# A change to a kernel

A Trainium2 kernel in raw Bass. Each change is traced through the code before it is run; then its result is given, and at the end why.

## The inputs

From the reference program:

~~~python
kernel_name = 'mk_prb_d1_jaxref_r8_855086'
_drawn_inputs = setup_inputs
def setup_inputs(seed: int=0):
    np.random.seed(seed)
    _w = jnp.asarray
    def _L0_attn_setup():
        import jax, jax.numpy as jnp
        import numpy as np
        DIM = 128
        NUM_HEADS = 16
        key = jax.random.key(seed)
        k_x, k_qw, k_qb, k_pw, k_pb = jax.random.split(key, 5)
        x = jax.random.normal(k_x, (2, 256, DIM), dtype=jnp.float32)
        s = 1.0 / np.sqrt(DIM)
        qkv_w = jax.random.uniform(k_qw, (3 * DIM, DIM), minval=-s, maxval=s, dtype=jnp.float32)
        qkv_b = jax.random.uniform(k_qb, (3 * DIM,), minval=-s, maxval=s, dtype=jnp.float32)
        proj_w = jax.random.uniform(k_pw, (DIM, DIM), minval=-s, maxval=s, dtype=jnp.float32)
        proj_b = jax.random.uniform(k_pb, (DIM,), minval=-s, maxval=s, dtype=jnp.float32)
        return {'x': x, 'qkv_w': qkv_w, 'qkv_b': qkv_b, 'proj_w': proj_w, 'proj_b': proj_b}
    _L0_attn_in = _L0_attn_setup()
    def _L0_ffn_setup():
        import jax, jax.numpy as jnp
        import numpy as np
        B, T, D, H, E, TOPK = (2, 256, 128, 512, 8, 2)
        def sq_relu(x):
            return jnp.square(jax.nn.relu(x))
        key = jax.random.key(seed)
        ks = jax.random.split(key, 6)
        s = 0.02
        return {'x': jax.random.normal(ks[0], (B, T, D), dtype=jnp.float32), 'W_router': jax.random.normal(ks[1], (D, E), dtype=jnp.float32) * s, 'W_up': jax.random.normal(ks[2], (E, D, H), dtype=jnp.float32) * s, 'W_down': jax.random.normal(ks[3], (E, H, D), dtype=jnp.float32) * s, 'W_sh_up': jax.random.normal(ks[4], (D, H), dtype=jnp.float32) * s, 'W_sh_down': jax.random.normal(ks[5], (H, D), dtype=jnp.float32) * s}
    _L0_ffn_in = _L0_ffn_setup()
    _d = {'L0_attn_x': _L0_attn_in['x'], 'L0_attn_qkv_w': _L0_attn_in['qkv_w'], 'L0_attn_qkv_b': _L0_attn_in['qkv_b'], 'L0_attn_proj_w': _L0_attn_in['proj_w'], 'L0_attn_proj_b': _L0_attn_in['proj_b'], 'L0_ffn_W_router': _L0_ffn_in['W_router'], 'L0_ffn_W_up': _L0_ffn_in['W_up'], 'L0_ffn_W_down': _L0_ffn_in['W_down'], 'L0_ffn_W_sh_up': _L0_ffn_in['W_sh_up'], 'L0_ffn_W_sh_down': _L0_ffn_in['W_sh_down']}
    _x0 = _d['L0_attn_x']
    _d['L0_attn_x'] = jax.random.normal(jax.random.fold_in(jax.random.key(seed), 1), (16, 256, 128), dtype=_x0.dtype)
    del _x0
    return _d
def setup_inputs(seed=0):
    import zlib
    import numpy as np
    out = dict(_drawn_inputs(seed))
    spreads = {}
    factors = {'L0_ffn_W_router': 3.229, 'L0_ffn_W_up': 3.105, 'L0_ffn_W_down': 2.84}
    for name, (base, spread) in spreads.items():
        noise = np.random.default_rng([zlib.crc32(name.encode()), seed]).standard_normal(out[name].shape)
        drawn = base * np.exp(spread * noise) if base else spread * noise
        out[name] = jnp.asarray(drawn.astype(out[name].dtype))
    for name, factor in factors.items():
        out[name] = (out[name] * factor).astype(out[name].dtype)
    return out
~~~

## The kernel

This version passes the check below. Parts that the changes do not touch are left out, as marked.

~~~python
from contextlib import ExitStack
import concourse.bass as bass
from concourse import mybir
F32 = mybir.dt.float32
F32R = mybir.dt.float32r
I32 = mybir.dt.int32
ALU = mybir.AluOpType
ACT = mybir.ActivationFunctionType
AX_X = mybir.AxisListType.X
P = 128
B, T, D = 16, 256, 128
NH, HD = 16, 8
QUADS, LANES = 4, 4
TT = T // P
TILES = B * TT
E, H = 8, 512
# ... lines 17 to 20 left out
SLOTS = 8
VW = 32
ONE = 2 * HD
CHUNK = 4
# ... lines 25 to 29 left out
PAIRS = TILES + E - 1
NT = 2 * PAIRS
LATE = FFNS - 4
# ... lines 33 to 47 stand in the diff
            return ctx.enter_context(nc.sbuf_tensor(name, shape, dt))
        def bank(name, n=1):
            return ctx.enter_context(nc.psum_tensor(name, [P, 512 * n], F32))
        def sem(name):
            return ctx.enter_context(nc.semaphore(name))
# ... lines 53 to 69 left out
        bias = sb("bias", [P, 2])
# ... lines 71 to 74 left out
        chosen_rows = sb("chosen_rows", [P, 4, TILES])
# ... lines 76 to 81 left out
        block_down = sb("block_down", [1, PAIRS], I32)
# ... lines 83 to 97 stand in the diff
        k_bands = sb("k_bands", [P, BANDS, QUADS, T], F32R)
# ... lines 99 to 101 left out
        max_rows = sb("max_rows", [8, 2, T], F32R)
        out_raw = sb("out_raw", [P, 2, T])
        recips = sb("recips", [P, 2, 2 * TT * LANES])
# ... lines 105 to 113 stand in the diff
              for a in (gathered[:, 1].rearrange("p a d -> p (a d)"), relu_T[:]) for k in range(2)]
        hr = probs[:, 0:2].rearrange("p r (c m) -> p r c m", c=HC)
        ys = gathered[:, 0]
        def v_home(c):
# ... lines 118 to 122 left out
            else:
# ... lines 124 to 129 stand in the diff
            return down_w[:, LATE:].rearrange("p e c d -> p (e c d)")[:, k * w:k * w + w].rearrange("p (t e) -> p t e", e=E)
# ... lines 131 to 133 left out
        pbank = bank("pbank")
        wbank = bank("wbank")
        fbank = bank("fbank")
        s_half = [sbank[:, 512 * k:512 * k + 512] for k in range(2)]
        t_half = [tbank[:, 512 * k:512 * k + 512] for k in range(2)]
        tokens_loaded = [sem(f"tokens_loaded{c}") for c in range(5)]
# ... lines 140 to 158 left out
        rstd_ready = sem("rstd_ready")
# ... lines 160 to 172 left out
        selectors_ready = sem("selectors_ready")
        same_ready = sem("same_ready")
        later_ready = sem("later_ready")
        tile_sums_done = sem("tile_sums_done")
        tile_sums_kept = sem("tile_sums_kept")
        counts_kept = sem("counts_kept")
        chosen_ready = sem("chosen_ready")
# ... lines 180 to 189 left out
        block_squared = sem("block_squared")
# ... lines 191 to 197 stand in the diff
        resid_biased = sem("resid_biased")
        qk_projected = sem("qk_projected")
        qk_hi_ready = sem("qk_hi_ready")
# ... lines 201 to 205 left out
        relu_ready = sem("relu_ready")
        hidden0_ready = sem("hidden0_ready")
        hidden1_ready = sem("hidden1_ready")
        batch_projected = sem("batch_projected")
# ... lines 210 to 227 left out
        def wait(eng, s, n):
            if n > 0:
                eng.wait_ge(s, n)
# ... lines 231 to 252 left out
        def _(sp):
            xv = x.rearrange("b (t p) d -> p (b t) d", p=P)
            ov = out.rearrange("b (t p) d -> p (b t) d", p=P)
            def tokens(k, t0, t1):
                sp.dma_start(X[:, t0:t1, :], xv[:, t0:t1, :]).then_inc(tokens_loaded[k], 16)
            tokens(0, 0, 4)
            for k, (dst, src) in enumerate(((wst[:], wqkvT), (rows[0:1, 0:384], bqkv), (rows[0:1, 384:512], bproj),
                                            (wrouter[:], w_router))):
                sp.dma_start(dst, src).then_inc(weights_loaded[k], 16)
            tokens(1, 4, 12)
            tokens(2, 12, 20)
            sp.dma_start(rawsh, w_sup).then_inc(shared_up_loaded, 16)
            tokens(3, 20, 26)
            tokens(4, 26, 32)
            sp.dma_start(down_w[:, 0], w_sdown.rearrange("(c p) d -> p c d", p=P)).then_inc(shared_down_loaded, 16)
            rows_of = wprojT.rearrange("(n g q d) c -> n q g d c", n=2, g=2, q=LANES)
            for n in range(2):
                for q in range(LANES):
                    for g in range(2):
                        to = 64 * n + 16 * q + HD * g
                        sp.dma_start(wproj[to:to + HD], rows_of[n, q, g]).then_inc(weights_loaded[4], 16)
            sp.wait_ge(bands_set, 2)
            def residual(b):
                sp.dma_start(resid[:, b % 2, :].rearrange("p (t d) -> p t d", t=TT),
                             xv[:, b * TT:b * TT + TT, :]).then_inc(resid_loaded[b % 2], 16)
            def place(c, dst, src, part):
# ... lines 279 to 285 stand in the diff
                place(c, q_bands, part_hi[:, r, 0, :], 0)
                place(c, q_bands, part_hi[:, r, 0, :], 2)
                place(c, k_bands, part_hi[:, r, 1, :], 0)
                place(c, k_bands, part_hi[:, r, 1, :], 1)
                sp.wait_ge(qk_lo_ready, c + 1)
                place(c, q_bands, part_lo[:, r, 0, :], 1)
                place(c, k_bands, part_lo[:, r, 1, :], 2)
            def maxima(c, n):
                sp.wait_ge(max_rows_ready, 2 * c + n + 1)
                sp.dma_start(q_bands[TOP::32, c % BANDS, 2 * n:2 * n + 2, :].bitcast(F32),
                             max_rows[:, n, :].bitcast(F32)).then_inc(maxes_placed[n], 16)
            def store(c):
                sp.wait_ge(batch_final, c + 1)
                sp.dma_start(ov[:, c * TT:c * TT + TT, :], X[:, c * TT:c * TT + TT, :]).then_inc(stored, 16)
            def body(b):
# ... lines 301 to 304 left out
                if has_maxima(b):
                    maxima(b + 1, 0)
                    wait(sp, batch_added, b)
# ... lines 308 to 317 left out
            def routed():
                sp.wait_ge(scattered[0], 16 * TILES)
                sp.wait_ge(scattered[1], 16 * TILES)
# ... lines 321 to 348 left out
            for b in ITERATIONS:
                body(b)
                if b in (1, 2, 4, 5):
                    if b == 4:
                        sp.wait_ge(places_ready, 2)
                    for e in {1: range(2), 2: range(2, 4), 4: range(4, 6), 5: range(6, 8)}[b]:
                        sp.dma_start(down_w[:, e + 1], w_down[e].rearrange("(c p) d -> p c d", p=P)).then_inc(down_loaded, 16)
                if b == 6:
                    sp.wait_ge(v_ready, 7)
# ... lines 358 to 363 left out
            sp.wait_ge(stored, 16 * B)
        @block.gpsimd
        def _(pool):
            nc.gpsimd.memset(ident[:], 0.0).then_inc(ident_ready, 1)
            pool.wait_ge(ident_ready, 1)
            nc.gpsimd.affine_select(out=ident[:], in_=ident[:], compare_op=ALU.not_equal, fill=1.0, base=0,
                                    pattern=[[-1, P]], channel_multiplier=1).then_inc(ident_ready, 1)
            nc.gpsimd.memset(k_bands[:].bitcast(F32), 1.0).then_inc(bands_set, 1)
            nc.gpsimd.memset(v_ones[:], 0.0).then_inc(v_ones_set, 1)
# ... lines 373 to 381 stand in the diff
                nc.gpsimd.iota(block_index[:], pattern=[[1, PAIRS]], base=0, channel_multiplier=0,
                               allow_small_or_imprecise_dtypes=True).then_inc(selectors_ready, 1)
            def add_bias(b):
                pool.wait_ge(resid_loaded[b % 2], 16 * (b // 2 + 1))
                x2 = resid[:, b % 2, :].rearrange("p (t d) -> p t d", t=TT)
                nc.gpsimd.tensor_tensor(x2, x2, bias_rows[:, D:].unsqueeze(1).to_broadcast([P, TT, D]),
                                        ALU.add).then_inc(resid_biased, 1)
            def after_scores(b, j):
                pool.wait_ge(scores_T_done, b * SLOTS + j + 1)
            def dispatch(n):
# ... lines 392 to 395 left out
                pool.indirect_dma_start(
                    out=slots, out_offset=bass.IndirectOffsetOnAxis(ap=place_of[:, k, t:t + 1], axis=0),
# ... lines 398 to 409 stand in the diff
                nc.gpsimd.tensor_tensor(up_lo[:], src, up_hi[:].bitcast(F32), ALU.subtract).then_inc(up_lo_ready, 1)
            selectors()
            pool.wait_ge(same_ready, 1)
            for h in range(2):
# ... lines 414 to 425 stand in the diff
                                                  ALU.subtract, ALU.mult)
# ... lines 427 to 432 left out
            def place():
# ... lines 434 to 436 left out
                for k in range(2):
                    link(nc.gpsimd.tensor_tensor(work, spot, table(1 + k), ALU.mult))
                    link(nc.gpsimd.tensor_tensor(halves[:, :, 0:4], work[:, :, 0:4], work[:, :, 4:8], ALU.add))
                    link(nc.gpsimd.tensor_tensor(halves[:, :, 4:6], halves[:, :, 0:2], halves[:, :, 2:4], ALU.add))
# ... lines 441 to 446 stand in the diff
                nc.gpsimd.tensor_tensor(
# ... lines 448 to 450 left out
                    ALU.add).then_inc(v_ready, 1)
# ... lines 452 to 455 left out
            for b in range(B):
# ... lines 457 to 461 left out
                if b == ROUTED_AT + 1:
                    for r in range(2):
                        pool.wait_ge(result_stored[r], 16 * ((PAIRS + 1 - r) // 2))
# ... lines 465 to 471 stand in the diff
                            if k == 0:
                                after_scores(b, j)
                            dispatch(sent)
# ... lines 475 to 481 stand in the diff
                collect(n)
        @block.scalar
        def _(act):
            def high_part(c):
                act.wait_ge(chunk_turned, c + 1)
                nc.scalar.activation(xT_hi[:, 512 * c:512 * c + 512], t_half[c % 2], ACT.Copy).then_inc(xT_hi_ready, 1)
            def roots(k, t0, t1):
                act.wait_ge(variances_ready, k)
                nc.scalar.activation(norms[:, 1, t0:t1], norms[:, 0, t0:t1], ACT.Sqrt).then_inc(roots_ready, 1)
# ... lines 491 to 495 left out
            def prepare(c):
                if c == 1:
                    roots(2, CHUNK, 3 * CHUNK)
                    act.wait_ge(rstd_ready, 2)
# ... lines 500 to 510 stand in the diff
            act.wait_ge(bias_ready, 1)
# ... lines 512 to 520 left out
            def routing(b, j):
                if (b, j) == (0, 2):
                    act.wait_ge(v_kept, B)
                    for c0, c1, a in ((0, 7, block_w), (7, 10, block_relu), (10, B, v_late)):
                        n = (c1 - c0) * TT
                        a = a[:].rearrange("p r h -> p (r h)")[:, 0:n * (E + D)].rearrange("p (t w) -> p t w", t=n)
# ... lines 527 to 533 stand in the diff
            def keep_route(c):
                for h, b in enumerate((fbank, obank)):
# ... lines 536 to 548 stand in the diff
                nc.scalar.activation(out_raw[:, n], obank[:, n * T:n * T + T], ACT.Copy).then_inc(out_kept, 1)
            def keep_maxima(c, n):
                act.wait_ge(maxes_turned, 2 * c + n + 1)
                wait(act, maxes_placed[n], 16 * c)
                a = T * (1 - n)
                nc.scalar.activation(max_rows[:, n, :], wbank[0:8, a:a + T], ACT.Copy).then_inc(max_rows_ready, 1)
            def keep_attn_T(c, with_maxima):
# ... lines 556 to 558 left out
                wait(act, batch_projected, c)
# ... lines 560 to 578 stand in the diff
                    if A:
                        act.wait_ge(scores_T_done, b * SLOTS + j + 1)
                        wait(act, values_done, b * QUADS + j // 2 - 1)
                        nc.scalar.activation(probs[:, j % 4, :], tbank[:], ACT.Exp, scale=SCALE).then_inc(exps_ready, 1)
                    if j == 0 and A:
# ... lines 584 to 596 stand in the diff
                        keep_output(b, 0)
# ... lines 598 to 609 left out
            def step(p, i, c):
                if has(p + 1):
                    act.wait_ge(block_w_loaded[(c + 1) % 4], i * 16 + ((c + 1) // 4 + 1) * 16)
                    wait_any(block_up_done, p * 2)
                    nc.scalar.activation(block_hi[:, (c + 1) % 2, :], block_w[:, (c + 1) % 4, :], ACT.Copy).then_inc(block_hi_ready, 1)
                if has(p):
                    for k in range(2):
                        act.wait_ge(block_up_done, p * 2 + (k + 1))
                        wait_any(block_squared, p * 2 + (k - 1))
                        nc.scalar.activation(block_relu[:, k, :], (t_half, (wbank[:], fbank[:]))[c % 2][k], ACT.Relu).then_inc(block_relu_ready, 1)
                if has(p + 1):
                    act.wait_ge(pair_turned, p + 2)
                    nc.scalar.activation(pair_hi[:].rearrange("p k d -> p (k d)"), s_half[0][:, 0:2 * P],
                                         ACT.Copy).then_inc(pair_hi_ready, 1)
                if has(p - 1):
# ... lines 625 to 627 left out
                    nc.scalar.activation(ys[:, 2 * r:2 * r + 2, :].rearrange("p k d -> p (k d)"), pbank[:, 0:2 * D],
                                         ACT.Copy).then_inc(result_ready, 1)
# ... lines 630 to 636 left out
        def _(dve):
# ... lines 638 to 642 left out
            def statistics(t0, t1):
                for t in range(t0, t1):
                    nc.vector.bn_stats(stats[:, t, :], X[:, t, :]).then_inc(dve_link, 1)
                chain[0] += t1 - t0
                dve.wait_ge(dve_link, chain[0])
                for t in range(t0, t1):
                    nc.vector.bn_aggr(mean_var[:, t, :], stats[:, t, :]).then_inc(dve_link, 1)
                chain[0] += t1 - t0
                dve.wait_ge(dve_link, chain[0])
                nc.vector.tensor_scalar(norms[:, 0, t0:t1], mean_var[:, t0:t1, 1], EPS, None, ALU.add).then_inc(variances_ready, 1)
            def inverse_roots(k, t0, t1):
                dve.wait_ge(roots_ready, k)
                v, y, z, w = (norms[:, n, t0:t1] for n in range(4))
                link(nc.vector.reciprocal(z, y))
                link(nc.vector.tensor_tensor(w, z, z, ALU.mult))
                link(nc.vector.tensor_tensor(w, w, v, ALU.mult))
                link(nc.vector.tensor_scalar(w, w, -0.5, 1.5, ALU.mult, ALU.add))
                link(nc.vector.tensor_tensor(y, w, z, ALU.mult))
                nc.vector.scalar_tensor_tensor(out=z, in0=mean_var[:, t0:t1, 0], scalar=-1.0, in1=y, op0=ALU.mult,
                                               op1=ALU.mult).then_inc(rstd_ready, 1)
                dve.wait_ge(rstd_ready, k)
# ... lines 664 to 672 left out
                                        ALU.subtract).then_inc(xT_lo_ready, 1)
# ... lines 674 to 687 stand in the diff
            statistics(0, CHUNK)
# ... lines 689 to 707 left out
            nc.vector.tensor_copy(bias_rows[:], wbank[:, 128:384]).then_inc(bias_ready, 1)
# ... lines 709 to 714 left out
            nc.vector.tensor_reduce(same[:], ident[:].rearrange("p (k e) -> p e k", e=E), AX_X, ALU.add).then_inc(same_ready, 1)
            dve.wait_ge(tokens_loaded[1], 16)
# ... lines 717 to 721 left out
            def choose(j):
# ... lines 723 to 742 left out
                if j == 4:
                    link(nc.vector.scalar_tensor_tensor(out=rest, in0=table(1), scalar=-2.0, in1=p, op0=ALU.mult, op1=ALU.add))
                if j == 5:
# ... lines 746 to 752 stand in the diff
                    link(nc.vector.tensor_scalar(chosen_rows[:, 2, :], chosen_rows[:, 2, :], 1e-6, None, ALU.add))
                    link(nc.vector.reciprocal(chosen_rows[:, 3, :], chosen_rows[:, 2, :]))
                    for k in range(2):
                        link(nc.vector.tensor_tensor(chosen_rows[:, k, :], chosen_rows[:, k, :], chosen_rows[:, 3, :], ALU.mult))
            def place(j):
# ... lines 758 to 765 left out
                if j == 1:
# ... lines 767 to 770 left out
                    nc.vector.tensor_scalar(tile_counts[:, 4, 1:E], ends[:, 0:E - 1], float(2 * P), None, ALU.mult).then_inc(expert_starts_ready, 1)
# ... lines 772 to 774 left out
                if j >= 2:
                    for e in ((0, 1, 2), (3, 4), (5, 6))[j - 2]:
                        link(nc.vector.scalar_tensor_tensor(out=block_expert[:], in0=block_index[:], scalar=ends[0:1, e:e + 1],
                                                            in1=block_expert[:], op0=ALU.is_ge, op1=ALU.add))
                if j == 4:
# ... lines 780 to 786 stand in the diff
                        in1=part_hi[:, c % 2, qk, :].bitcast(F32), op0=ALU.add, op1=ALU.subtract)
                ins.then_inc(qk_lo_ready, 1)
            def row_maxima(c, j):
                g, pair = j // 2, j % 2
                dve.wait_ge(scores_done, c * SLOTS + j + 1)
                wait(dve, maxes_turned, 2 * (c - 1) + g // 2 + 1)
                nc.vector.tensor_reduce(maxes[:, g // 2, :, 2 * pair:2 * pair + 2, g % 2].rearrange("p t q -> p q t"),
                                        sbank[:].rearrange("p (q t k) -> p q t k", q=2, t=TT), AX_X, ALU.max,
                                        negate=True).then_inc(maxes_ready, 1)
# ... lines 796 to 802 stand in the diff
                dve.wait_ge(last_relu_ready, n + 1)
                nc.vector.tensor_tensor(o, o, o, ALU.mult).then_inc(last_squared, 1)
            def normalise(c, n):
                dve.wait_ge(out_turned, 2 * c + n + 1)
                wait(dve, attn_turned, c)
# ... lines 808 to 817 left out
            def add_batch(c):
                dve.wait_ge(batch_projected, c + 1)
# ... lines 820 to 822 left out
                if c < B - 1:
                    nc.vector.tensor_tensor(early[:, c, :] if c < EARLY else Xf[:, c * TT * D:(c + 1) * TT * D], fbank[:, 0:T],
                                            resid[:, c % 2, :], ALU.add).then_inc(batch_added, 1)
                else:
                    nc.vector.tensor_tensor(X[:, c * TT:c * TT + TT, :], sbank[:].rearrange("p (t w) -> p t w", t=TT)[:, :, 0:D],
# ... lines 828 to 843 stand in the diff
                F, A, N, Q = has_end(b), has_values(b), has_maxima(b), has_projections(b)
# ... lines 845 to 854 stand in the diff
                        place(PLACE[b, j])
                    if N:
                        row_maxima(b + 1, j)
                    if (b, j) in FINAL:
                        first_expert(FINAL[b, j])
                    if divmod(b * SLOTS + j - 1, SLOTS) in FINAL:
                        second_expert(FINAL[divmod(b * SLOTS + j - 1, SLOTS)])
                    if j == 2 and Q:
                        low_qk(b + 2)
                    if j == 3 and F:
                        normalise(b - 1, 1)
                    if j in (1, 2) and b == B - 1:
# ... lines 867 to 876 left out
            def step(p, i, c):
# ... lines 878 to 881 left out
                if has(p):
                    for k in range(2):
# ... lines 884 to 886 left out
                        nc.vector.tensor_tensor(hr[:, c % 2, 2 * k:2 * k + 2, :].rearrange("p c m -> p (c m)"), block_relu[:, k, :],
                                                block_relu[:, k, :], ALU.mult).then_inc(block_squared, 1)
# ... lines 889 to 903 left out
        def _(pe):
# ... lines 905 to 908 left out
            def transposed(c):
# ... lines 910 to 915 left out
                wait(pe, xT_lo_ready, c - 1)
# ... lines 917 to 919 left out
            def route(c):
                pe.wait_ge(wrouter_split, 1)
                pe.wait_ge(xT_lo_ready, c + 1)
                for h, b in enumerate((fbank, obank)):
                    wait(pe, v_kept, 2 * c + h - 1)
# ... lines 925 to 929 left out
            def fill(n, to=obank):
                for _ in range(n):
                    nc.tensor.matmul(to[:, 0:P], ident[:], ident[:], start=True, stop=True)
# ... lines 933 to 938 left out
            nc.tensor.matmul(wbank[:, 128:384], rows[0:1, 512:640], rows[0:1, 256:512],
                             start=True, stop=True).then_inc(bias_in_bank, 1)
            fill(6)
# ... lines 942 to 963 stand in the diff
                return xT_hi[:, cols], xT_lo[:, cols]
            def project(c):
                pe.wait_ge(xT_lo_ready, c // 2 + 1)
                wait(pe, qk_lo_ready, c)
                for qk in range(2):
                    ins = three(pbank[:, qk * T:qk * T + T], wqk_hi[:, qk, :], wqk_lo[:, qk, :], *tokens_T(c))
                ins.then_inc(qk_projected, 1)
            def up(c, n):
                if n == 0:
                    wait(pe, batch_added, c)
                    if c == 0:
                        pe.wait_ge(counts_kept, 1)
                else:
                    pe.wait_ge(relu_ready, 2 * c + 1)
# ... lines 978 to 981 left out
            def down_and_project(c, t):
                pe.wait_ge(hidden0_ready, c + 1)
                pe.wait_ge(hidden1_ready, c + 1)
# ... lines 985 to 989 left out
                if t == TT - 1:
                    ins.then_inc(batch_projected, 1)
            def last_up(n):
                pe.wait_ge(maxes_ready, B * SLOTS)
# ... lines 994 to 1039 left out
            def scores(b, j):
                N, A = has_maxima(b), has_values(b)
# ... lines 1042 to 1069 left out
            def body(b):
                F, A, N, Q = has_end(b), has_values(b), has_maxima(b), has_projections(b)
                for j in range(SLOTS):
# ... lines 1073 to 1079 left out
                    if j == 0:
                        if A:
                            wait(pe, attn_ready, 2 * b - 1)
# ... lines 1083 to 1087 left out
                        if b == B - 1:
                            last_up(0)
# ... lines 1090 to 1097 stand in the diff
                            up(b - 1, 0)
                        if b == B - 1:
# ... lines 1100 to 1109 left out
                    if j == 3:
                        if F and A:
# ... lines 1112 to 1117 stand in the diff
                        if N:
# ... lines 1119 to 1129 left out
                    if j == 6 and A:
# ... lines 1131 to 1134 left out
                        turn(b, 0)
# ... lines 1136 to 1144 stand in the diff
                        route(ROUTE[b, j])
# ... lines 1146 to 1178 left out
            def routed():
                pe.wait_ge(maxes_ready, (ROUTED_AT + 2) * SLOTS)
# ... lines 1181 to 1195 left out
def kernel(L0_attn_x, L0_attn_qkv_w, L0_attn_qkv_b, L0_attn_proj_w, L0_attn_proj_b, L0_ffn_W_router,
# ... lines 1197 to 1211 left out
    results = nc.dram_tensor("results", (NT * P, D), F32, kind="Internal").ap()
    build(nc, *args, slots, results, out)
    return run_bass_kernel_spmd(nc, [arrays], core_ids=[0]).results[0]["out_0"]
~~~

## The check

Each version is built for the chip and then run in the instruction-level simulator with its race detector on. The run must end, and the outputs must be finite and agree with the reference within bounds. A version can fail by a data race, a semaphore race, a deadlock, NaN or inf, wrong values, a read of memory that it has not written, or a refusal by the build. The simulator fills memory that was never written with NaN and refuses most reads of bytes that still belong to an earlier tile.

## Change 1, to the kernel above

~~~diff
--- before.py
+++ after.py
@@ -33,15 +33,17 @@
 ROUTED_AT = 8
 TURN = {(-2, 3): 1, (-2, 5): 2, (-1, 0): 3, (-1, 2): 4, (-1, 4): 5, (-1, 6): 6, (-1, 7): 7}
 ROUTE = {(-2, 2): 0, (-1, 1): 1, (-1, 3): 2, (-1, 4): 3, (-1, 5): 4, (-1, 7): 5, (0, 0): 6, (0, 1): 7}
-STATISTICS = (-2, 7)
 CHOOSE = {(0, 3): (0, 1), (0, 4): (2,), (0, 5): (3,), (0, 6): (4,), (0, 7): (5,), (1, 0): (6,), (3, 0): (7,)}
 PLACE = {(1, 2): 0, (1, 3): 1, (2, 2): 2, (3, 2): 3, (4, 2): 4}
+PROJECT = {(c - 2, 1) if c < 3 else (c - 3, 3): c for c in range(B)}
 FIRST = (1, 6)
 SHARE = (2, 1, 1, 1, 1, 1, 1, 1)
 EARLY = 1
-FINAL = {(ROUTED_AT + 1 + (c + 1) // 2, 0 if c % 2 else 5): c for c in range(B - 1)}
+GATHER = [(b, j) for b in range(ROUTED_AT + 1, B) for j in (0, 1, 2, 3, 3, 4, 5, 6, 7)]
+FINAL = {divmod(max(b * SLOTS + j + 3, (c + 2) * SLOTS), SLOTS): c for c, (b, j) in enumerate(GATHER[3::4])}
+RING = 3
 WIDE = 256
-FILL = {(-2, 3): 22, (-1, 0): 16, (0, 3): 3, (0, 4): 3, (0, 5): 3, (0, 6): 2, (0, 7): 4}
+FILL = {(-2, 3): 22, (-1, 0): 16}
 def build(nc, x, wqkvT, bqkv, wprojT, bproj, w_router, w_up, w_down, w_sup, w_sdown, slots, results, out):
     with ExitStack() as ctx:
         def sb(name, shape, dt=F32):
@@ -83,15 +85,11 @@
         place_of = sb("place_of", [P, 2, TILES], I32)
         pair_hi = sb("pair_hi", [P, 2, P], F32R)
         pair_lo = sb("pair_lo", [P, 2, P], F32R)
-        gathered = sb("gathered", [P, 2, 2 * TT, D])
+        gathered = sb("gathered", [P, RING, 2 * TT, D])
         resid = sb("resid", [P, 2, TT * D])
         early = sb("early", [P, EARLY, TT * D])
-        later = sb("later", [P, 2, TILES * E], F32R)
+        later = sb("later", [P, 2, TILES * E])
         same = sb("same", [P, E])
-        same_once = sb("same_once", [P, E], F32R)
-        sel = sb("sel", [P, 2, P], F32R)
-        chosen = sb("chosen", [P, TILES, E], F32R)
-        tile_sums = sb("tile_sums", [P, 2, P], F32R)
         part_hi = sb("part_hi", [P, 2, 2, T], F32R)
         part_lo = sb("part_lo", [P, 2, 2, T], F32R)
         q_bands = sb("q_bands", [P, BANDS, QUADS, T], F32R)
@@ -105,9 +103,11 @@
         attn = sb("attn", [P, TT, D])
         attn_T = sb("attn_T", [P, T])
         relu_T = sb("relu_T", [P, 2 * T])
+        relu_T1 = sb("relu_T1", [P, 2 * T])
         hidden_T = sb("hidden_T", [P, HC, T])
         v_late = sb("v_late", [P, B - 10, TT * (E + D)])
         rows = probs[0:1].rearrange("p a b -> p (a b)")
+        sel = gathered[:, 0, 0:2, :]
         rawsh = out_raw[:].rearrange("p n t -> p (n t)")
         wst = gathered[:, 1].rearrange("p a d -> p (a d)")[:, 0:3 * D]
         xs = [a.rearrange("p (k d) -> p k d", d=D)[:, 2 * k:2 * k + 2]
@@ -124,6 +124,7 @@
                 a = v_late[:, c - 10, :]
             return a.rearrange("p (t w) -> p t w", t=TT)
         last_hidden = block_w[:].rearrange("p r (c m) -> p (r c) m", m=T)[:, 0:HC]
+        tile_sums = gathered[:, 0, 2:4, :]
         counts = down_w[:, LATE:].rearrange("p e c d -> p (e c d)")[:, 6 * TILES * E:7 * TILES * E + E]
         def table(k):
             w = TILES * E
@@ -191,7 +192,7 @@
         pair_down_done = sem("pair_down_done")
         result_ready = sem("result_ready")
         result_stored = [sem("result_stored0"), sem("result_stored1")]
-        rows_gathered = [sem("rows_gathered0"), sem("rows_gathered1")]
+        rows_gathered = [sem(f"rows_gathered{c}") for c in range(RING)]
         batch_final = sem("batch_final")
         first_expert_added = sem("first_expert_added")
         resid_loaded = [sem("resid_loaded0"), sem("resid_loaded1")]
@@ -279,7 +280,7 @@
                 sp.dma_start(dst[part::4, c % BANDS, :, :].bitcast(F32), src.bitcast(F32)).then_inc(bands_placed[c % 2], 16)
             def bands(c):
                 r = c % 2
-                sp.wait_ge(qk_hi_ready, c + 1)
+                sp.wait_ge(qk_hi_ready, 2 * c + 2)
                 if c == 1:
                     sp.wait_ge(slots_zeroed, 32)
                 wait(sp, scores_T_done, (c - BANDS + 1) * SLOTS)
@@ -373,9 +374,9 @@
             pool.wait_ge(v_ones_set, 1)
             nc.gpsimd.memset(v_ones[:].rearrange("p r t (h c) -> p (r t h) c", c=VW)[:, :, ONE:ONE + 1], 1.0).then_inc(v_ones_set, 1)
             def selectors():
-                nc.gpsimd.memset(sel[:].bitcast(F32), 1.0).then_inc(selectors_ready, 1)
+                nc.gpsimd.memset(sel, 1.0).then_inc(selectors_ready, 1)
                 pool.wait_ge(selectors_ready, 1)
-                nc.gpsimd.affine_select(out=sel[:, 0, :], in_=sel[:, 0, :].bitcast(F32), compare_op=ALU.is_gt, fill=0.0, base=0,
+                nc.gpsimd.affine_select(out=sel[:, 0, :], in_=sel[:, 0, :], compare_op=ALU.is_gt, fill=0.0, base=0,
                                         pattern=[[1, P]], channel_multiplier=-1).then_inc(selectors_ready, 1)
                 nc.gpsimd.iota(tile_starts[:], pattern=[[2 * P, TILES]], base=0, channel_multiplier=0,
                                allow_small_or_imprecise_dtypes=True).then_inc(selectors_ready, 1)
@@ -398,12 +399,12 @@
                     in_=X[:, t, :], in_offset=None).then_inc(scattered[r], 16)
             def collect(n):
                 c, k, t = n // 4, n // 2 % 2, n % 2
-                if n % 4 == 0 and c >= 2:
-                    pool.wait_ge(batch_final, c - 1)
+                if n % 4 == 0 and c >= RING:
+                    pool.wait_ge(batch_final, c - RING + 1)
                 pool.indirect_dma_start(
-                    out=gathered[:, c % 2, k * TT + t, :], out_offset=None, in_=results,
+                    out=gathered[:, c % RING, k * TT + t, :], out_offset=None, in_=results,
                     in_offset=bass.IndirectOffsetOnAxis(ap=place_of[:, k, c * TT + t:c * TT + t + 1], axis=0),
-                ).then_inc(rows_gathered[c % 2], 16)
+                ).then_inc(rows_gathered[c % RING], 16)
             def split(src):
                 nc.gpsimd.tensor_copy(up_hi[:], src).then_inc(up_hi_ready, 1)
                 pool.wait_ge(up_hi_ready, 1)
@@ -414,12 +415,11 @@
                 nc.gpsimd.tensor_copy(later[:, h, 0:TILES * E].rearrange("p (t e) -> p t e", e=E),
                                       same[:].unsqueeze(1).to_broadcast([P, TILES, E])).then_inc(later_ready, 1)
                 pool.wait_ge(later_ready, 2 * h + 1)
-                nc.gpsimd.affine_select(out=later[:, h, 0:TILES * E], in_=later[:, h, 0:TILES * E].bitcast(F32), compare_op=ALU.is_gt, fill=0.0,
+                nc.gpsimd.affine_select(out=later[:, h, 0:TILES * E], in_=later[:, h, 0:TILES * E], compare_op=ALU.is_gt, fill=0.0,
                                         base=-P * h, pattern=[[1, TILES * E]], channel_multiplier=-1).then_inc(later_ready, 1)
-            nc.gpsimd.tensor_copy(same_once[:], same[:]).then_inc(later_ready, 1)
             pool.wait_ge(shared_up_loaded, 16)
             split(rawsh)
-            pool.wait_ge(rstd_ready, 4)
+            pool.wait_ge(rstd_ready, 3)
             for c in range(CHUNKS - POOLED, CHUNKS):
                 for t in range(CHUNK * c, CHUNK * c + CHUNK):
                     ins = nc.gpsimd.tensor_scalar(X[:, t, :], X[:, t, :], mean_var[:, t, 0:1], norms[:, 1, t:t + 1],
@@ -441,6 +441,11 @@
                     link(nc.gpsimd.tensor_tensor(spots, halves[:, :, 4:5], halves[:, :, 5:6], ALU.add))
                     nc.gpsimd.tensor_copy(place_of[:, k, :], chosen_rows[:, 2, :]).then_inc(places_ready, 1)
                     pool.wait_ge(places_ready, k + 1)
+            def hidden0(c):
+                pool.wait_ge(relu_ready, 2 * c + 1)
+                wait(pool, batch_projected, c)
+                nc.gpsimd.tensor_tensor(hidden_T[:, 0:2, :].rearrange("p c m -> p (c m)"), relu_T[:], relu_T[:],
+                                        ALU.mult).then_inc(hidden0_ready, 1)
             def keep_values(c):
                 pool.wait_ge(v_kept, c + 1)
                 wait(pool, values_done, (c - 1) * QUADS)
@@ -465,7 +470,9 @@
                 for j in range(SLOTS):
                     if j == 2 and b + 1 < B:
                         keep_values(b + 1)
-                    if b > 1 and j == 3:
+                    if j == 3 and b > 0:
+                        hidden0(b - 1)
+                    if j == 5 and b > 1:
                         add_bias(b)
                     for k in range(SHARE[j]):
                         if FIRST <= (b, j) < (ROUTED_AT + 1, 0) and sent < 2 * TILES:
@@ -475,7 +482,7 @@
                             sent += 1
                     if b > ROUTED_AT:
                         after_scores(b, j)
-                        for _ in range(2 if j == 3 else 1):
+                        for _ in range(GATHER.count((b, j))):
                             collect(fetched)
                             fetched += 1
             for n in range(fetched, 4 * B):
@@ -500,11 +507,10 @@
                     standardise(1)
                     standardise(2)
                 if c == 3:
-                    roots(3, 3 * CHUNK, 5 * CHUNK)
+                    roots(3, 3 * CHUNK, TILES)
                     act.wait_ge(rstd_ready, 3)
                     standardise(3)
                     standardise(4)
-                    roots(4, 5 * CHUNK, TILES)
                 high_part(c)
             roots(1, 0, CHUNK)
             high_part(0)
@@ -527,7 +533,7 @@
                         nc.scalar.activation(table(0)[:, c0 * TT:c1 * TT, :], a[:, :, 0:E], ACT.Exp, scale=-1.0).then_inc(exp_logits_ready, 1)
                 if (b, j) == (1, 0):
                     act.wait_ge(tile_sums_done, 1)
-                    nc.scalar.activation(tile_sums[:].rearrange("p h d -> p (h d)"), fbank[:, 0:2 * P], ACT.Copy).then_inc(tile_sums_kept, 1)
+                    nc.scalar.activation(tile_sums.rearrange("p h d -> p (h d)"), fbank[:, 0:2 * P], ACT.Copy).then_inc(tile_sums_kept, 1)
                 if (b, j) == (1, 1):
                     act.wait_ge(counted, 1)
                     nc.scalar.activation(counts, fbank[:, 0:TILES * E + E], ACT.Copy).then_inc(counts_kept, 1)
@@ -536,13 +542,11 @@
                     act.wait_ge(logits_ready, 2 * c + h + 1)
                     nc.scalar.activation(v_home(2 * c + h), b[:].rearrange("p (t w) -> p t w", t=TT)[:, :, 0:E + D],
                                          ACT.Copy).then_inc(v_kept, 1)
-            def high_qk(c):
+            def high_qk(c, qk):
                 act.wait_ge(qk_projected, c + 1)
                 wait(act, bands_placed[c % 2], 96 * (c // 2))
-                for qk in range(2):
-                    ins = nc.scalar.activation(part_hi[:, c % 2, qk, :], pbank[:, qk * T:qk * T + T], ACT.Identity,
-                                               bias=bias[:, qk:qk + 1])
-                ins.then_inc(qk_hi_ready, 1)
+                nc.scalar.activation(part_hi[:, c % 2, qk, :], pbank[:, qk * T:qk * T + T], ACT.Identity,
+                                     bias=bias[:, qk:qk + 1]).then_inc(qk_hi_ready, 1)
             def keep_output(c, n):
                 act.wait_ge(values_done, c * QUADS + 2 * n + 2)
                 wait(act, out_turned, 2 * (c - 1) + n + 1)
@@ -560,19 +564,12 @@
                 nc.scalar.activation(attn_T[:], wbank[:, 0:T], ACT.Copy).then_inc(attn_T_ready, 1)
             def relu(c, n):
                 act.wait_ge(up_done, 2 * c + n + 1)
-                if n == 0:
-                    wait(act, hidden1_ready, c)
-                else:
-                    act.wait_ge(hidden0_ready, c + 1)
-                nc.scalar.activation(relu_T[:], fbank[:], ACT.Relu).then_inc(relu_ready, 1)
+                wait(act, (hidden0_ready, hidden1_ready)[n], c)
+                nc.scalar.activation((relu_T, relu_T1)[n][:], fbank[:], ACT.Relu).then_inc(relu_ready, 1)
             def last_relu(n):
                 act.wait_ge(last_up_done, n + 1)
                 nc.scalar.activation(last_hidden[:, 2 * n:2 * n + 2, :].rearrange("p c m -> p (c m)"), s_half[n],
                                      ACT.Relu).then_inc(last_relu_ready, 1)
-            def square(c):
-                act.wait_ge(relu_ready, 2 * c + 1)
-                wait(act, batch_projected, c)
-                nc.scalar.activation(hidden_T[:, 0:2, :].rearrange("p c m -> p (c m)"), relu_T[:], ACT.Square).then_inc(hidden0_ready, 1)
             def body(b):
                 F, A, N, Q = has_end(b), has_values(b), has_maxima(b), has_projections(b)
                 for j in range(SLOTS):
@@ -584,13 +581,15 @@
                         keep_maxima(b, 1)
                     if j == 1 and F:
                         keep_output(b - 1, 1)
-                    if j == 1 and Q:
-                        high_qk(b + 2)
+                    if (b, j) in PROJECT and j == 1:
+                        for qk in range(2):
+                            high_qk(PROJECT[b, j], qk)
+                    if j in (5, 6) and (b, 3) in PROJECT:
+                        high_qk(PROJECT[b, 3], j - 5)
                     if j in (0, 1) and b == B - 1:
                         last_relu(j)
                     if j == 2 and F and A:
                         relu(b - 1, 0)
-                        square(b - 1)
                     if j == 3 and F and A:
                         relu(b - 1, 1)
                     if j == 5 and A:
@@ -674,14 +673,13 @@
             def prepare(c):
                 if c == 1:
                     inverse_roots(2, CHUNK, 3 * CHUNK)
-                    dve.wait_ge(tokens_loaded[2], 16)
-                    statistics(3 * CHUNK, 5 * CHUNK)
+                    for k in range(2, 5):
+                        dve.wait_ge(tokens_loaded[k], 16)
+                    statistics(3 * CHUNK, TILES)
                 else:
                     low_part(c - 1)
                 if c == 2:
-                    inverse_roots(3, 3 * CHUNK, 5 * CHUNK)
-                if c == 4:
-                    inverse_roots(4, 5 * CHUNK, TILES)
+                    inverse_roots(3, 3 * CHUNK, TILES)
             nc.vector.memset(rows[0:1, 512:1024], 1.0)
             nc.vector.memset(q_bands[:].bitcast(F32), 0.0).then_inc(bands_set, 1)
             dve.wait_ge(tokens_loaded[0], 16)
@@ -746,7 +744,7 @@
                     best(1, rest)
                 if j == 6:
                     first(1)
-                    nc.vector.tensor_tensor(chosen[:], table(1), table(2), ALU.add).then_inc(chosen_ready, 1)
+                    nc.vector.tensor_tensor(table(5), table(1), table(2), ALU.add).then_inc(chosen_ready, 1)
                 if j == 7:
                     dve.wait_ge(places_ready, 2)
                     link(nc.vector.tensor_tensor(chosen_rows[:, 2, :], chosen_rows[:, 0, :], chosen_rows[:, 1, :], ALU.add))
@@ -780,7 +778,7 @@
                     nc.vector.tensor_scalar(block_down[:], block_expert[:], 1.0, float(H), ALU.add, ALU.mult).then_inc(block_expert_ready, 1)
                     nc.vector.tensor_scalar(block_up[:], block_expert[:], float(P), None, ALU.mult).then_inc(block_expert_ready, 1)
             def low_qk(c):
-                dve.wait_ge(qk_hi_ready, c + 1)
+                dve.wait_ge(qk_hi_ready, 2 * c + 2)
                 for qk in range(2):
                     ins = nc.vector.scalar_tensor_tensor(
                         out=part_lo[:, c % 2, qk, :], in0=pbank[:, qk * T:qk * T + T], scalar=bias[:, qk:qk + 1],
@@ -796,7 +794,7 @@
             def hidden1(c):
                 dve.wait_ge(relu_ready, 2 * c + 2)
                 wait(dve, batch_projected, c)
-                nc.vector.tensor_tensor(hidden_T[:, 2:4, :].rearrange("p c m -> p (c m)"), relu_T[:], relu_T[:],
+                nc.vector.tensor_tensor(hidden_T[:, 2:4, :].rearrange("p c m -> p (c m)"), relu_T1[:], relu_T1[:],
                                         ALU.mult).then_inc(hidden1_ready, 1)
             def last_squares(n):
                 o = last_hidden[:, 2 * n:2 * n + 2, :].rearrange("p c m -> p (c m)")
@@ -828,16 +826,16 @@
                                             resid[:, c % 2, :].rearrange("p (t d) -> p t d", t=TT), ALU.add).then_inc(batch_added, 1)
             def first_expert(c):
                 dve.wait_ge(batch_added, c + 1)
-                dve.wait_ge(rows_gathered[c % 2], (c // 2 + 1) * 64)
+                dve.wait_ge(rows_gathered[c % RING], (c // RING + 1) * 64)
                 for t in range(TT):
                     o = X[:, c * TT + t, :]
-                    nc.vector.scalar_tensor_tensor(out=o, in0=gathered[:, c % 2, t, :], scalar=chosen_rows[:, 0, c * TT + t:c * TT + t + 1],
+                    nc.vector.scalar_tensor_tensor(out=o, in0=gathered[:, c % RING, t, :], scalar=chosen_rows[:, 0, c * TT + t:c * TT + t + 1],
                                                    in1=early[:, c, t * D:t * D + D] if c < EARLY else o, op0=ALU.mult, op1=ALU.add).then_inc(first_expert_added, 1)
             def second_expert(c):
                 dve.wait_ge(first_expert_added, (c + 1) * TT)
                 for t in range(TT):
                     o = X[:, c * TT + t, :]
-                    ins = nc.vector.scalar_tensor_tensor(out=o, in0=gathered[:, c % 2, TT + t, :], scalar=chosen_rows[:, 1, c * TT + t:c * TT + t + 1],
+                    ins = nc.vector.scalar_tensor_tensor(out=o, in0=gathered[:, c % RING, TT + t, :], scalar=chosen_rows[:, 1, c * TT + t:c * TT + t + 1],
                                                          in1=o, op0=ALU.mult, op1=ALU.add)
                 ins.then_inc(batch_final, 1)
             def body(b):
@@ -845,10 +843,6 @@
                 for j in range(SLOTS):
                     if (b, j) in TURN:
                         prepare(TURN[b, j])
-                    if (b, j) == STATISTICS:
-                        for k in range(3, 5):
-                            dve.wait_ge(tokens_loaded[k], 16)
-                        statistics(5 * CHUNK, TILES)
                     for k in CHOOSE.get((b, j), ()):
                         choose(k)
                     if (b, j) in PLACE:
@@ -942,22 +936,22 @@
             transposed(0)
             fill(7)
             pe.wait_ge(wqk_split, 1)
-            all_chosen = chosen[:].rearrange("p t e -> p (t e)")
+            chosen = table(5).rearrange("p t e -> p (t e)")
             def sum_tiles():
                 pe.wait_ge(chosen_ready, 1)
                 pe.wait_ge(selectors_ready, 4)
                 for h in range(2):
-                    ins = nc.tensor.matmul(fbank[:, h * P:h * P + P], all_chosen[:, h * P:h * P + P], sel[:, 1, :], start=True, stop=True)
+                    ins = nc.tensor.matmul(fbank[:, h * P:h * P + P], chosen[:, h * P:h * P + P], sel[:, 1, :], start=True, stop=True)
                 ins.then_inc(tile_sums_done, 1)
             def count():
                 pe.wait_ge(tile_sums_kept, 1)
-                pe.wait_ge(later_ready, 5)
+                pe.wait_ge(later_ready, 4)
                 n = TILES * E
-                nc.tensor.matmul(fbank[:, 0:n], sel[:, 0, :], all_chosen, start=True, stop=False)
+                nc.tensor.matmul(fbank[:, 0:n], sel[:, 0, :], chosen, start=True, stop=False)
                 for h in range(2):
                     nc.tensor.matmul(fbank[:, 0:n], tile_sums[:, h, :], later[:, h, 0:n], start=False, stop=h == 1)
                 for h in range(2):
-                    ins = nc.tensor.matmul(fbank[:, n:n + E], tile_sums[:, h, :], same_once[:], start=h == 0, stop=h == 1)
+                    ins = nc.tensor.matmul(fbank[:, n:n + E], tile_sums[:, h, :], same[:], start=h == 0, stop=h == 1)
                 ins.then_inc(counted, 1)
             def tokens_T(c):
                 cols = slice(c * T, c * T + T)
@@ -1090,8 +1084,8 @@
                         if b == 1:
                             sum_tiles()
                     if j == 1:
-                        if Q:
-                            project(b + 2)
+                        if (b, j) in PROJECT:
+                            project(PROJECT[b, j])
                         if b == 1:
                             count()
                         if F and A:
@@ -1112,6 +1106,8 @@
                             up(b - 1, 1)
                         if b == B - 1:
                             last_down(0)
+                        if (b, j) in PROJECT:
+                            project(PROJECT[b, j])
                     if j == 4:
                         if F:
                             turn_attn(b - 1)
@@ -1136,9 +1132,9 @@
                         values(b, 2)
                     if j == 7 and F and A:
                         down_and_project(b - 1, 1)
-                    if b < 0 and (b, j) in FILL:
+                    if (b, j) in FILL:
                         pe.wait_ge(bias_ready, 1)
-                    fill(FILL.get((b, j), 0), wbank if b < 0 else fbank)
+                        fill(FILL[b, j], wbank)
                     if (b, j) in TURN:
                         transposed(TURN[b, j])
                     if (b, j) in ROUTE:
~~~

### Trace

1. The hunks, in order.
- Constants: `STATISTICS` goes. `PROJECT`, `GATHER` and `RING = 3` arrive, `FINAL` is recomputed and `FILL` shrinks.
- Buffers: `gathered` gets 3 slots and `relu_T1` is added. `later` becomes F32, `same_once` goes. `sel` and `tile_sums` alias `gathered[:, 0]`, and `chosen` becomes `table(5)`.
- Semaphores: there are three `rows_gathered`. `qk_hi_ready` now counts 2 per batch, waited as `2 * c + 2` by SP and DVE.
- Pool: F32 selectors, `later_ready` loses one increment, `rstd_ready` 3, `collect` uses the ring, new `hidden0`, `add_bias` at j 5.
- Act: one `roots(3, ...)` up to TILES, `high_qk(c, qk)` is split, `relu` writes two buffers, `square` goes.
- DVE: statistics are merged, `hidden1` reads `relu_T1`, the expert adds use the ring.
- PE: F32 matmuls in `sum_tiles` and `count`, `project(PROJECT[b, j])` at j 1 or j 3, the `FILL` fills only on `wbank`.

2. Statistics. Does every `variances_ready`, `roots_ready` and `rstd_ready` value still arrive? The ranges are 0:4, 4:12 and 12:32, giving three increments each. Act's `roots(3)` waits 3 and Pool waits `rstd_ready` 3. DVE `prepare(2)` waits `roots_ready` 3, issued in Act's `prepare(3)`, as the old third root was. The token DMAs on SP are issued before its `bands_set` wait, so the printed waits close.

3. Selectors. `sel` takes rows 0:2 and `tile_sums` rows 2:4 of `gathered[:, 0]`, each row 128 floats, so they are disjoint. The other user, `ys`, belongs to the routed phase, and `collect` starts at b 9. `count()` runs at (1,1). Both operands of every matmul in `sum_tiles` and `count` are now F32. `later_ready` gets 2 per half, so 4, matching `wait_ge(later_ready, 4)`. Whether `table(5)` is scratch for `best` or `first` stands in omitted lines; `counts` starts at table 6, so that neighbour is disjoint.

4. Gather ring. GATHER has 7 * 9 = 63 entries; `[3::4]` gives 15, c 0 to 14.
- c=0: entry 3 is (9,3), 75+3 = 78, so (9,6).
- c=1: entry 7 is (9,6), 78+3 = 81, so (10,1).
- c=13: entry 55 is (15,1), giving 124, so (15,4).
- c=14: entry 59 is (15,4), giving 127, raised to 128, so (16,0), where the old map also put it.

`collect(12)` (c=3) reuses slot 0 and waits `batch_final` 1, produced at (9,7) on DVE, before its Pool turn at (10,3). The wait `(c // RING + 1) * 64` is 128 for c=3, and c=3's DMAs cannot start until c=0 has been consumed. The ring closes.

5. Hidden halves. Pool `hidden0(c)` waits `relu_ready` 2c+1 and `batch_projected` c, reads SBUF only and increments `hidden0_ready`. `relu(c, 0)` waits `hidden0_ready` c before rewriting `relu_T`; `relu(c, 1)` waits `hidden1_ready` c before rewriting `relu_T1`. PE waits on both halves. For b=9, Pool waits for the routed results first and then reaches (9,3), while Act writes `relu_T` for batch 8 at (9,2), after routed. This closes.

6. Projection order. `PROJECT`: c=0 at (-2,1), 1 at (-1,1), 2 at (0,1), 3 at (0,3), 4 at (1,3), through 15 at (12,3). Act handles c=3 at (0,5) and (0,6). DVE's `low_qk(b + 2)` at j 2 is unchanged, so `low_qk(3)` runs at (1,2). `project(c)` waits `qk_lo_ready` c: for c=4 at (1,3), `low_qk(3)` at (1,2) has to finish. `high_qk(4)` waits `bands_placed[0]` 96, batches 0 and 2 sharing that semaphore, with 96 * (4 // 2) = 192 being the actual value needed.

7. Correction to step 6: for c=4 the threshold is 192, bands 0 and 2 complete. `bands(2)` needs `qk_lo_ready` 3, from DVE (0,2), so Act at (1,5) finds it reachable. `part_hi` is thus safe from overwrite.

8. `pbank` now stays live from `project(c)` at (c-3,3) until `low_qk(c)` at (c-2,2), across a body boundary. Does anything else write it in between? The routed phase does use it: Act's step copies `pbank[:, 0:2 * D]` into `ys` and increments `result_ready`. Those 256 columns are the q half of the projection, `pbank[:, 0:T]`, since T = 256 = 2 * D. The pair results must be put there by PE.

9. When does that phase run? PE's `routed()` begins with `pe.wait_ge(maxes_ready, (ROUTED_AT + 2) * SLOTS)`, which is 80. `row_maxima(b + 1, j)` gives 8 per body, so 80 is reached when DVE has done `row_maxima(9, 7)` in (8,7). The phase is therefore after (8,7). Before it, `project(11)` ran at (8,3) and Act took the high parts at (8,5) and (8,6).

10. Could DVE's `low_qk(11)` slip in before the phase? It stands at (9,2), behind `row_maxima(10, 0)`, which waits `scores_done` 81. PE signals that in body 9, behind its routed matmuls; the Trainium skill's TensorE page says matmuls complete in program order. So the read comes after every pair result was written, and it is ordered, which makes it no race. In the old order `project(11)` at (9,1) came after the phase, with `low_qk(11)` at (9,2).

11. What results? `low_qk(11)` computes `pbank + bias - part_hi`. In the q half `pbank` now holds the last pair's down result y, so q_lo = y + bias - q_hi. The bands add q_hi·k_hi, q_lo·k_hi and q_hi·k_lo, so the score is about (y + bias)·k instead of q·k. No NaN arises: y is finite and the row maxima come from the same bands. Every other batch has its project and low pair on one side of the phase: `project(10)` at (7,3) with `low_qk(10)` at (8,2), and `project(12)` at (9,3) with `low_qk(12)` at (10,2).

12. Size of the error. Batch 11 gets attention weights from the last pair's down result in place of its q. q and k elements are about 0.58 in spread, so the softmax weights shift by tens of percent. The attention output moves by as much as its own token-dependent part, around 0.01 to 0.03 after the projection, across all 256 tokens. The 2-way float32r split shows the kernel aims far below that, though the bounds are not printed.

13. Weighing. The waits of steps 2, 4, 5 and 7 close, with only `table(5)` open on omitted lines. The certain fault on every schedule is `low_qk(11)` reading `pbank` after the routed phase has overwritten its q half. Its accesses are ordered, so the forecast is finite but wrong values in batch 11. The remaining doubt is whether the bounds are loose enough to let that through.

Verdict before the run: it gives wrong values (chance of passing: 12 in 100).

### Result

The version passed the check.

## Why change 1 passed

A near version deadlocked:

~~~text
DeadlockException: Deadlock detected!
simulate(): machine quiescent with 5 timeline(s) still parked — deadlock:
  Core 0: PL waits for DVE, DVE waits for PE, PE waits for PL.
  The program has branches, so an instruction said to be still to come may never run.
  Core 0: PL is stuck at I-1337 (RegisterMove, just before kernel.py:403): batch_final (Sem173) is 12 and must be >= 13. DVE I-3672 (TensorScalarPtr, kernel.py:837) would add 1, but comes 5 instructions after I-3665, where DVE is stuck; 3 more instructions would add to it.
[cut]
~~~

From that version to this one (the hunks that bear on the fault; 4 others are left out):

~~~diff
--- before.py
+++ after.py
@@ -40,6 +40,7 @@
 SHARE = (2, 1, 1, 1, 1, 1, 1, 1)
 EARLY = 1
-FINAL = {(ROUTED_AT + 1 + (c + 1) // 2, 0 if c % 2 else 5): c for c in range(B - 1)}
-SECOND = {divmod(b * SLOTS + j + (1 if c % 2 else 2), SLOTS): c for (b, j), c in FINAL.items()}
+GATHER = [(b, j) for b in range(ROUTED_AT + 1, B) for j in (0, 1, 2, 3, 3, 4, 5, 6, 7)]
+FINAL = {divmod(max(b * SLOTS + j + 3, (c + 2) * SLOTS), SLOTS): c for c, (b, j) in enumerate(GATHER[3::4])}
+RING = 3
 WIDE = 256
 FILL = {(-2, 3): 22, (-1, 0): 16}
@@ -85,5 +86,5 @@
         pair_hi = sb("pair_hi", [P, 2, P], F32R)
         pair_lo = sb("pair_lo", [P, 2, P], F32R)
-        gathered = sb("gathered", [P, 2, 2 * TT, D])
+        gathered = sb("gathered", [P, RING, 2 * TT, D])
         resid = sb("resid", [P, 2, TT * D])
         early = sb("early", [P, EARLY, TT * D])
@@ -399,10 +400,10 @@
             def collect(n):
                 c, k, t = n // 4, n // 2 % 2, n % 2
-                if n % 4 == 0 and c >= 2:
-                    pool.wait_ge(batch_final, c - 1)
+                if n % 4 == 0 and c >= RING:
+                    pool.wait_ge(batch_final, c - RING + 1)
                 pool.indirect_dma_start(
-                    out=gathered[:, c % 2, k * TT + t, :], out_offset=None, in_=results,
+                    out=gathered[:, c % RING, k * TT + t, :], out_offset=None, in_=results,
                     in_offset=bass.IndirectOffsetOnAxis(ap=place_of[:, k, c * TT + t:c * TT + t + 1], axis=0),
-                ).then_inc(rows_gathered[c % 2], 16)
+                ).then_inc(rows_gathered[c % RING], 16)
             def split(src):
                 nc.gpsimd.tensor_copy(up_hi[:], src).then_inc(up_hi_ready, 1)
@@ -851,6 +852,6 @@
                     if (b, j) in FINAL:
                         first_expert(FINAL[b, j])
-                    if (b, j) in SECOND:
-                        second_expert(SECOND[b, j])
+                    if divmod(b * SLOTS + j - 1, SLOTS) in FINAL:
+                        second_expert(FINAL[divmod(b * SLOTS + j - 1, SLOTS)])
                     if j == 2 and Q:
                         low_qk(b + 2)
~~~

The riskiest place is Pool's wait before it refills a gather slot. This change also moves `hidden0` to Pool, and PE waits for it with `pe.wait_ge(hidden0_ready, c + 1)`, so a blocked Pool can now stop PE.

In the near version `collect(56)` (c=14, slot (15,2)) waits `batch_final` 13. The 13th increment is batch 12's second add. The old `FINAL` puts batch 12 at (15,5) and `SECOND` puts its second add at (15,7). Pool issues `hidden0(14)` only at (15,3), after the blocked collect. PE lacks those halves and DVE stands behind PE. The message shows this cycle, with `batch_final` at 12. Which PE-fed wait holds DVE is not named.

With `RING = 3` the same collect waits for 14 - 3 + 1 = 12, which is batch 11. Entry 47 of `GATHER` is (14,2), so its first add is at (14,5) and its second at (14,6), before Pool's (15,2). In general entry 4c stands 8 slots after entry 4(c-3)+3, and the second add needs 4 of them. The deciding rule comes from the code: an in-order queue must not wait for work that needs a later instruction of that queue.

The pass does not clear `pbank` for batch 11. It shows only that the check did not fail.

On a chip. No chip run of this version is shown, and a pass in the simulator leaves that open.

The trace in hindsight. Step 12 turned a suspected overwrite into a failure. It assumed unprinted bounds tighter than its own estimate of 0.01 to 0.03, in one batch of sixteen, beside a residual drawn with unit spread. That small ratio was computable before the run.

Steps 8 to 11 have printed support: `project(11)` at (8,3), `low_qk(11)` in body 9, and Act's read of `pbank[:, 0:2 * D]`. PE's pair write and the place where `routed()` is called are left out, however, so "certain on every schedule" in step 13 was too strong. The passing version has whatever is there. Whether the low part is spoiled, with the check too loose to see it, is not run.

Step 4 closed the ring on data reuse and tried only c=3. It also misread the old map, which gives c=14 (16,5), not (16,0). Step 5 noted that PE waits on both halves, one of them now from Pool, but never set that against Pool's own recycling waits, so the c=14 collect at (15,2), ahead of `hidden0(14)`, was not compared with batch 11's second add at (14,6).

To carry over. When work that PE needs moves onto a queue that also waits to recycle buffers, compare each recycling wait with the slot of its producer through to the last batch. Set a suspected value error against the scale of the output before calling it a failure.
